# A change to a kernel

A Trainium2 kernel in Tile. Each change is traced through the code before it is run; then its result is given, and at the end why.

## The inputs

From the reference program:

~~~python
kernel_name = 'mk_gnn_resnorm_d4_gnn_r8_2e389d'
~~~

The reference program's inputs, by name, type and shape:

~~~text
x: float32 [12500, 32]
src: int32 [200000]
dst: int32 [200000]
edge_attr_10: float32 [200000, 10]
edge_attr_3: float32 [200000, 3]
edge_attr_5: float32 [200000, 5]
edge_weight: float32 [200000]
edge_weight1: float32 [200000, 1]
L0_gnn_W: float32 [6, 8, 8]
L1_gnn_lambda_max: float32 [1]
L1_gnn_cheb_W: float32 [96, 32]
L1_gnn_cheb_b: float32 [32]
L1_gnn_gat_W_src: float32 [32, 32]
L1_gnn_gat_b_src: float32 [32]
L1_gnn_gat_W_dst: float32 [32, 32]
L1_gnn_gat_b_dst: float32 [32]
L1_gnn_gat_attn: float32 [1, 32]
L2_gnn_W1: float32 [10, 16]
L2_gnn_W2: float32 [16, 896]
~~~

## The kernel

This version passes the check below. Parts that the changes do not touch are left out, as marked.

~~~python
# ... lines 1 to 5 stand in the diff
from concourse.bass import ds
from concourse.masks import make_identity
from concourse._compat import with_exitstack
F32 = mybir.dt.float32
I32 = mybir.dt.int32
I16 = mybir.dt.int16
BF16 = mybir.dt.bfloat16
AF = mybir.ActivationFunctionType
ALU = mybir.AluOpType
AX = mybir.AxisListType
PSUM = bass.MemoryType.PSUM
DRAM = bass.MemoryType.DRAM
PE = mybir.EngineType.PE
DVE = mybir.EngineType.DVE
P = 128
N, E, D, M = 12500, 200000, 32, 8
NB = -(-N // P)
NP = NB * P
TAIL = N - (NB - 1) * P
U, GT = 4, 4
C = U * GT
NTICK = -(-E // (C * P))
NT = NTICK * C
NG = NTICK * GT
EP = NT * P
W = 2
NBW = NB + W
ST, DC, CH, PITCH, BF = 68, 6144, 3072, 13, 46
SA, KT = 10, 16
# ... lines 35 to 42 left out
class Graph:
    def __init__(self, ctx, tc, a):
        nc = self.nc = tc.nc
        self.tc, self.a = tc, a
        const = ctx.enter_context(tc.tile_pool(name="const", bufs=1))
        self.ident = const.tile([P, P], F32, name="ident")
        make_identity(nc, self.ident)
        self.identb = const.tile([P, P], BF16, name="identb")
        nc.vector.tensor_copy(self.identb, self.ident)
# ... lines 52 to 56 left out
        self.pw = const.tile([P, W], F32, name="pw")
        nc.gpsimd.iota(self.pw, pattern=[[P, W]], base=0, channel_multiplier=1,
                       allow_small_or_imprecise_dtypes=True)
        self.dstf = const.tile([P, NG, U], F32, name="dstf")
        self.b0 = const.tile([P, NG], F32, name="b0")
        self.bcur = const.tile([P, NG], F32, name="bcur")
        self.bi = const.tile([1, NG], I32, name="bi")
# ... lines 64 to 66 left out
        with tc.tile_pool(name="pre", bufs=1) as pre, \
                tc.tile_pool(name="preps", bufs=2, space=PSUM) as pps:
# ... lines 69 to 87 left out
            for k, o in ((0, self.b0), (1, span)):
                bc = pps.tile([P, NG], F32, name="bc")
                for c in range(4):
                    nc.tensor.matmul(bc[:, c * K:(c + 1) * K],
                                     mm[:, k * 4 + c:k * 4 + c + 1].to_broadcast([K, P]),
                                     self.ident[:K, :K], start=True, stop=True)
                nc.vector.tensor_copy(o, bc)
            widest = pre.tile([P, 1], F32, name="widest")
            nc.vector.tensor_reduce(widest, span, AX.X, ALU.max)
# ... lines 97 to 102 left out
    def over_edges(self, name, gathers, tiles, body, engines=(DVE,), before=None, dt=F32, unroll=2,
# ... lines 104 to 106 left out
        width, tdt = gathers[0].shape[1], gathers[0].dtype
        nc.vector.tensor_copy(self.bcur, self.b0)
        with tc.tile_pool(name=f"{name}_pipe", bufs=1) as pool, \
                tc.tile_pool(name=f"{name}_oh", bufs=ohbufs) as ohp, tc.For_i(0, self.rounds, 1):
            self.begin(self.bcur, before)
            nc.vector.tensor_scalar(self.bcur, self.bcur, float(W), float(NB), op0=ALU.add,
                                    op1=ALU.min)
            def load(pipe, s):
                idx = pipe.intermediate_tile([P, ng, C], I32, name="idx")
                nc.sync.dma_start(idx, a["ends"][ds(s, 1), :, 0:ng, :].rearrange("o p n c -> p (o n) c"))
                return idx
            def gather(pipe, s, idx):
                g = pipe.intermediate_tile([P, C, ng, width], tdt, name="g")
                for c in range(C):
                    for k, table in enumerate(gathers):
                        nc.gpsimd.indirect_dma_start(
                            out=g[:, c, k, :], out_offset=None, in_=table[:, :],
                            in_offset=bass.IndirectOffsetOnAxis(ap=idx[:, k, c:c + 1], axis=0))
                got = [g]
                for k, (shape, source) in enumerate(tiles):
                    t = pipe.intermediate_tile(shape, source(0).dtype, name=f"in{k}")
                    nc.sync.dma_start(t, source(s))
                    got.append(t)
                return tuple(got)
            def compute(pipe, s, got):
                g, *rest = got if isinstance(got, tuple) else (got,)
                def block(q, engines=engines):
                    return nc.values_load(self.bi[0:1, ds(s * GT + q, 1)], engines=engines,
                                          min_val=0, max_val=NB)
                def onehot(q):
                    return self.onehot(ohp, s * GT + q, dt)
                body(s, g, rest, block, onehot)
            tc.For_i_pipelined([load, gather, compute], 0, NTICK, 1, pool=pool, unroll=unroll,
                               staged_num_bufs=bufs)
    def begin(self, b, before=None):
        nc = self.nc
        nc.vector.tensor_copy(self.bi, b[0:1, :])
        nc.vector.scalar_tensor_tensor(
            self.rel, b[:, :, None].to_broadcast([P, NG, U]), -float(P), self.dstf,
# ... lines 146 to 152 stand in the diff
            src = one.tile([P, NT], I32, name="src")
            nc.sync.dma_start(src, a["src_col"])
# ... lines 155 to 162 stand in the diff
                if t >= NTICK:
# ... lines 164 to 174 stand in the diff
                    nc.sync.dma_start(i, source(t))
                    got.append(i)
                state[t] = got
    def block(self, k, after=(), engines=(DVE,)):
        with ExitStack() as stack:
            for i in after:
                stack.enter_context(self.tc.issue_after(i.ins))
            return self.nc.values_load(self.bi[0:1, ds(k, 1)], engines=engines, min_val=0, max_val=NB)
    def onehot(self, pool, k, dt):
        oh = pool.tile([P, U, W * P], dt, name="oh")
        for u in range(U):
            self.nc.vector.tensor_scalar(oh[:, u, :], self.iota if dt is F32 else self.iotab,
                                         self.relf[:, ds(k * U + u, 1)], None, op0=ALU.is_equal)
        return oh
    def add_to_nodes(self, psum, acc, b, oh, feat, width):
        nc = self.nc
        ps = psum.tile([P, W, width], F32, name="ps")
        for h in range(W):
            for u in range(U):
                nc.tensor.matmul(ps[:, h, :], oh[:, u, h * P:(h + 1) * P], feat(u),
                                 start=(u == 0), stop=(u == U - 1))
        to = acc[:, ds(b, W), 0:width]
        return nc.vector.tensor_tensor(to, to, ps, op=ALU.add)
class Counts:
    def __init__(self, ctx, tc, a, gr, dram):
        self.nc, self.tc, self.a, self.gr = tc.nc, tc, a, gr
        self.matrix = dram.tile([NP, 1 << PITCH], BF16, name="matrix")
        self.keyrow = dram.tile([NTICK, C * P], F32, name="keyrow")
        const = ctx.enter_context(tc.tile_pool(name="counts", bufs=1))
        self.flag = const.tile([1, 1], F32, name="flag")
        self.flagi = const.tile([1, 2], I32, name="flagi")
    def order(self, row16):
        nc, tc, a = self.nc, self.tc, self.a
        with tc.tile_pool(name="row", bufs=1) as rp, \
                tc.tile_pool(name="rowps", bufs=1, space=PSUM) as rps:
            dst = rp.tile([NTICK, C, P], I32, name="dst")
            nc.scalar.dma_start(dst.rearrange("s c e -> s (c e)"), a["dst_row"])
            src = rp.tile([NTICK, C, P], I32, name="src")
            nc.scalar.dma_start(src.rearrange("s c e -> s (c e)"), a["src_row"])
            r16 = rp.tile([NTICK, C * P], I16, name="r16")
            nc.vector.tensor_copy(r16, dst.rearrange("s c e -> s (c e)"))
            nc.scalar.dma_start(row16[:, :], r16)
            mn = rp.tile([NTICK, C], F32, name="mn")
            mx = rp.tile([NTICK, C], F32, name="mx")
            nc.vector.tensor_reduce(mn, dst, AX.X, ALU.min)
            nc.vector.tensor_reduce(mx, dst, AX.X, ALU.max)
            key = rp.tile([NTICK, C * P], I32, name="key")
            nc.vector.tensor_single_scalar(key, dst.rearrange("s c e -> s (c e)"), KEY - 1,
                                           op=ALU.bitwise_and)
            keyf = rp.tile([NTICK, C * P], F32, name="keyf")
            nc.vector.scalar_tensor_tensor(keyf, src.rearrange("s c e -> s (c e)"), float(KEY), key,
                                           op0=ALU.mult, op1=ALU.add)
            nc.scalar.dma_start(self.keyrow[:, :], keyf)
            nx = rp.tile([NTICK, 2 * C], F32, name="nx")
            nc.vector.memset(nx, 1.0e9)
            nc.vector.tensor_copy(nx[:, 0:C], mn)
            nc.sync.dma_start(nx[0:NTICK - 1, C:], mn[1:NTICK, :])
            mxn = rp.tile([NTICK, C], F32, name="mxn")
# ... lines 233 to 238 left out
            of = rp.tile([NTICK, 5], F32, name="of")
# ... lines 240 to 261 left out
            sums = rp.tile([NTICK, 1], F32, name="sums")
# ... lines 263 to 265 left out
            ps = rps.tile([1, 1], F32, name="ps")
# ... lines 267 to 272 left out
    def clear(self, s, zero):
        self.nc.scalar.dma_start(self.matrix[ds(s * P, P), 0:DC], zero)
    def build(self):
        nc, tc, a, gr = self.nc, self.tc, self.a, self.gr
        T0, T1 = SA * C, ST * C
        with tc.tile_pool(name="cnt", bufs=1) as one, tc.tile_pool(name="cntw", bufs=2) as work, \
                tc.tile_pool(name="cntps", bufs=1, space=PSUM) as psum:
            val = one.tile([P, T1], BF16, name="val")
            nc.vector.memset(val, 0.0)
            with tc.If(self.simple() > 0):
                src = one.tile([P, T1], I32, name="src")
# ... lines 284 to 290 left out
                at = one.tile([P, T1], I32, name="at")
# ... lines 292 to 311 left out
                def place(eq, others, tiles, sp):
# ... lines 313 to 326 left out
                    to = work.tile([P, k], I32, name=f"to{others}")
# ... lines 328 to 337 left out
                last = []
                for b in range((T1 - T0) // KT):
                    t = T0 + b * KT
                    row = work.tile([P, KT + 2, P], F32, name="row")
# ... lines 342 to 354 left out
                    for k in range(KT):
# ... lines 356 to 359 left out
                        else:
                            last = [i]
# ... lines 362 to 388 left out
            ps = psum.tile([1, P], F32, name="ps")
# ... lines 390 to 396 left out
def split3(nc, pool, name, y, shape, y3=None):
    *outer, n = shape
    if y3 is None:
        y3 = pool.tile([P, *outer, 3, n], BF16, name=f"{name}3")
    r = pool.tile([P, *outer, n], F32, name=f"{name}r")
    nc.scalar.copy(y3[:, :, 0, :], y)
    nc.vector.tensor_tensor(r, y, y3[:, :, 0, :], op=ALU.subtract)
    nc.scalar.copy(y3[:, :, 1, :], r)
    nc.vector.tensor_tensor(y3[:, :, 2, :], r, y3[:, :, 1, :], op=ALU.subtract)
    return y3
def layernorm(tc, x, add):
    nc = tc.nc
    with tc.tile_pool(name="ln", bufs=1) as pool:
# ... lines 410 to 426 left out
    to = table.rearrange("(b p) d -> p b d", p=P)
# ... lines 428 to 431 left out
def kernel_body(ctx: ExitStack, tc: tile.TileContext, a: dict, out: bass.AP):
    nc = tc.nc
    gr = Graph(ctx, tc, a)
    ident = gr.ident
    node = ctx.enter_context(tc.tile_pool(name="node", bufs=1))
    dram = ctx.enter_context(tc.tile_pool(name="tables", bufs=1, space=DRAM))
    tables = [dram.tile([NP, D], F32, name=f"table{k}") for k in range(2)]
# ... lines 439 to 441 left out
    counts = Counts(ctx, tc, a, gr, dram)
# ... lines 443 to 445 left out
    half = NB // 2
# ... lines 447 to 452 left out
    with tc.tile_pool(name="l0a", bufs=1) as outer:
        acc = outer.tile([P, NB, D + 1], F32, name="acc")
        with tc.tile_pool(name="l0", bufs=1) as one, tc.tile_pool(name="l0w", bufs=2) as work:
# ... lines 456 to 468 left out
                    ft = work.tile([P, C, F0], F32, name="ft")
# ... lines 470 to 552 left out
                src = one.tile([P, (NTICK - ST) * C], I32, name="src")
# ... lines 554 to 580 left out
                        pt = psum.tile([P, per, D], F32, name="pt", tag="ps")
# ... lines 582 to 602 left out
                        oh = ohp.tile([P, U, W * P], BF16, name="oh")
# ... lines 604 to 617 left out
                acc3 = one.tile([P, NBW, 3 * D], F32, name="acc3")
# ... lines 619 to 626 left out
    with tc.tile_pool(name="l1", bufs=1) as one, ExitStack() as after:
# ... lines 628 to 647 left out
        with tc.tile_pool(name="cheb", bufs=1) as cp:
            X = cp.tile([P, NB, 3 * D], F32, name="X")
# ... lines 650 to 652 left out
            for layer in range(2):
# ... lines 654 to 668 left out
                with tc.tile_pool(name=f"mm{layer}", bufs=3) as work, \
                        tc.tile_pool(name=f"mmps{layer}", bufs=2, space=PSUM) as psum:
                    for b in range(0, NB, 4):
                        n = min(4, NB - b)
                        pt = psum.tile([3 * D, 4, P], F32, name="pt")
# ... lines 674 to 677 left out
                        po = psum.tile([P, 4, D], F32, name="po")
# ... lines 679 to 683 left out
        att = after.enter_context(tc.tile_pool(name="att", bufs=1))
        fd3 = att.tile([P, NBW, 3, D], BF16, name="fd3")
        nc.vector.memset(fd3[:, NB:, :, :], 0.0)
        with tc.tile_pool(name="gmm", bufs=3) as work, \
                tc.tile_pool(name="gmmps", bufs=2, space=PSUM) as psum:
# ... lines 689 to 692 left out
                pt = psum.tile([D, 4, P], F32, name="pt")
# ... lines 694 to 697 left out
                po = psum.tile([P, 4, 2, D], F32, name="po")
# ... lines 699 to 708 left out
        acc3 = att.tile([P, NBW, 3 * (D + 1)], F32, name="acc3")
        nc.vector.memset(acc3, 0.0)
        ncol = att.tile([P, NG, W], F32, name="ncol")
        ncolf = ncol.rearrange("p g w -> p (g w)")
        sel = att.tile([3 * C, C, P], BF16, name="sel")
        with tc.tile_pool(name="selp", bufs=1) as sp:
# ... lines 715 to 718 left out
        def before(bcur):
# ... lines 720 to 722 left out
        def attend(name, over, deep):
            with tc.tile_pool(name=f"{name}w", bufs=2) as work, \
                    tc.tile_pool(name=f"{name}o", bufs=deep) as keep, \
                    tc.tile_pool(name=f"{name}pr", bufs=2, space=PSUM) as psr, \
                    tc.tile_pool(name=f"{name}pp", bufs=1, space=PSUM) as psp:
                last = []
                def prep(s, gx, row):
                    oht = keep.tile([P, GT, W, U * P], BF16, name="oht")
                    pf = work.tile([P, C, 3, D], F32, name="pf", bufs=1)
                    for q in range(GT):
                        for w in range(W):
                            i = nc.vector.tensor_scalar(
                                oht[:, q, w, :], row[:, q * U * P:(q + 1) * U * P],
                                ncolf[:, ds((s * GT + q) * W + w, 1)], None, op0=ALU.is_equal)
                        b = gr.block(s * GT + q, [i, *last], (PE,))
                        ps = psp.tile([P, U, 3 * D], F32, name="pf")
                        for u in range(U):
                            for w in range(W):
                                i = nc.tensor.matmul(
                                    ps[:, u, :], oht[:, q, w, u * P:(u + 1) * P],
                                    fd3[:, ds(b + w, 1)].rearrange("p o k d -> p (o k d)"),
                                    start=(w == 0), stop=(w == W - 1))
                        last[:] = [i] if isinstance(s, int) or q < GT - 1 else []
                        nc.scalar.copy(pf[:, q * U:(q + 1) * U],
                                       ps.rearrange("p u (k d) -> p u k d", k=3))
                    z = work.tile([P, C, D], F32, name="z", bufs=1)
                    nc.vector.tensor_tensor(z, pf[:, :, 0, :], pf[:, :, 1, :], op=ALU.add)
                    nc.vector.tensor_tensor(z, z, pf[:, :, 2, :], op=ALU.add)
                    nc.vector.tensor_tensor(z, z, gx, op=ALU.add)
                    nc.vector.scalar_tensor_tensor(z, z, 0.2, z, op0=ALU.mult, op1=ALU.max)
                    nc.vector.tensor_tensor(z, z, attn[:, None, :].to_broadcast([P, C, D]), op=ALU.mult)
                    lg = keep.tile([P, 1, C], F32, name="lg")
                    nc.vector.tensor_reduce(lg[:, 0, :], z, AX.X, ALU.add)
                    l3 = split3(nc, work, "l", lg, (1, C))
                    pt = psp.tile([3 * C, P], BF16, name="pt")
                    nc.tensor.transpose(pt, l3.rearrange("p o k c -> p (o k c)"), gr.identb)
                    lt = work.tile([3 * C, P], BF16, name="lt")
                    nc.scalar.copy(lt, pt)
                    return gx, oht, lg, lt
                def main(s, gx, oht, lg, lt):
                    mo = work.tile([P, GT * W, 1], F32, name="mo")
                    mw = work.tile([P, GT * W, 1], F32, name="mw")
                    for q in range(GT):
                        pr = psr.tile([P, U * P], F32, name="pr")
                        for u in range(U):
                            i = nc.tensor.matmul(pr[:, u * P:(u + 1) * P], sel[:, q * U + u, :], lt,
                                                 start=True, stop=True)
                        pen = work.tile([P, W, U * P], BF16, name="pen")
                        nc.scalar.activation(pen, oht[:, q], AF.Copy, scale=-LOW, bias=LOW)
                        b = gr.block(s * GT + q, [i])
                        here = mx[:, ds(b, W)]
                        nc.vector.tensor_copy(mo[:, q * W:(q + 1) * W, 0], here)
                        for w in range(W):
                            k = q * W + w
                            junk = work.tile([P, U * P], BF16, name="junk")
                            nc.vector.tensor_tensor_reduce(junk, pen[:, w, :], pr, 1.0, mo[:, k, :],
                                                           op0=ALU.add, op1=ALU.max,
                                                           accum_out=mw[:, k, :])
                        nc.vector.tensor_copy(here, mw[:, q * W:(q + 1) * W, 0])
                    return gx, oht, lg, mo, mw
                def post(s, gx, oht, lg, mo, mw):
# ... lines 784 to 796 left out
                    ft = work.tile([P, C, D + 1], F32, name="ft", bufs=1)
# ... lines 798 to 800 left out
                    f3 = split3(nc, work, "ft", ft, (C, D + 1))
                    for q in range(GT):
                        po = psp.tile([P, U, W * P], BF16, name="po")
# ... lines 804 to 807 left out
                        oh = work.tile([P, U, W * P], BF16, name="oh")
                        nc.scalar.copy(oh, po)
                        b = gr.block(s * GT + q, [i])
                        ps = psp.tile([P, W, 3 * (D + 1)], F32, name="ps", bufs=2)
# ... lines 812 to 816 left out
                        for w in range(W):
                            to = acc3[:, ds(b + w, 1), :].rearrange("p o f -> p (o f)")
# ... lines 819 to 826 left out
        with way.Else():
            attend("gl", lambda prep, main, post: gr.over_edges(
                "gatg", [tables[0]], [([P, C * P], rows_of)],
                lambda s, g, rest, block, onehot: post(s, *main(s, *prep(s, g[:, :, 0, :], *rest))),
                before=before, dt=BF16), 2)
# ... lines 832 to 837 left out
        nc.vector.tensor_tensor(h, acc3[:, 0:NB, 0:D], den[:, :, None].to_broadcast([P, NB, D]),
# ... lines 839 to 841 left out
    store_table(nc, tables[1], x)
    with tc.tile_pool(name="l2a", bufs=1) as outer:
        acc3 = outer.tile([P, NBW, 3 * D], F32, name="acc3")
        nc.vector.memset(acc3, 0.0)
        with tc.tile_pool(name="l2", bufs=1) as one:
# ... lines 847 to 849 left out
            R = P // U
            w1 = one.tile([U * 10, U, R], F32, name="w1")
# ... lines 852 to 854 left out
            with tc.tile_pool(name="w2p", bufs=1) as wp:
# ... lines 856 to 859 left out
                for u in range(U):
                    nc.sync.dma_start(w1[u * 10:(u + 1) * 10, u, 0:16], a["W1"])
                    for e in range(2):
                        for k, r in enumerate(((0, 2, 4), (1, 3, 6))[e]):
                            nc.sync.dma_start(wz[u * R + e * 16:u * R + (e + 1) * 16,
                                                 k * 8:(k + 1) * 8, :], a["W2i"][:, r])
                        nc.scalar.dma_start(rv[u * R:u * R + 16, e], a["W2"][:, 5 + e])
# ... lines 867 to 870 left out
                nc.vector.scalar_tensor_tensor(wv, rv[:, 1], -ve / 3.0, wv, op0=ALU.mult, op1=ALU.add)
            wzf = wz.rearrange("p o c -> p (o c)")
            wvf = wv.rearrange("p o i -> p (o i)")
            w1f = w1.rearrange("p u c -> p (u c)")
            xd3 = one.tile([P, NBW, 3, D], BF16, name="xd3")
            nc.vector.memset(xd3[:, NB:, :, :], 0.0)
            with tc.tile_pool(name="nv", bufs=1) as np_:
                split3(nc, np_, "xd", x, (NB, D), xd3[:, 0:NB])
                nv = np_.tile([P, NT, 3], F32, name="nv")
                nc.sync.dma_start(nv, a["vec_col"])
                nn = np_.tile([P, NT, 4], F32, name="nn")
                r = np_.tile([P, NT], F32, name="r")
                nc.scalar.dma_start(r, a["norm_col"])
                nc.vector.tensor_scalar(nn[:, :, 3], r, TANH_GAIN, None, op0=ALU.mult)
                sq = np_.tile([P, NT, 3], F32, name="sq")
                nc.scalar.activation(sq, nv, AF.Square)
                nc.vector.tensor_reduce(r, sq, AX.X, ALU.add)
                nc.scalar.activation(r, r, AF.Sqrt)
                nc.vector.reciprocal(r, r)
                nc.vector.tensor_tensor(nn[:, :, 0:3], nv, r[:, :, None].to_broadcast([P, NT, 3]),
                                        op=ALU.mult)
                nc.sync.dma_start(normal[:, :], nn.rearrange("p t j -> p (t j)"))
            ncol = one.tile([P, NG, W], F32, name="ncol")
            ncolf = ncol.rearrange("p g w -> p (g w)")
            def before(bcur):
# ... lines 896 to 1046 stand in the diff
        layernorm(tc, x, acc3[:, 0:NB, 0:D])
    with tc.tile_pool(name="l3s", bufs=1) as one:
        t = one.tile([P, NB, D], F32, name="t")
        y3 = one.tile([P, NB, 3, D], BF16, name="y3")
        with tc.tile_pool(name="sp3", bufs=1) as sp:
            store_table(nc, tables3[4], split3(nc, sp, "y", x, (NB, D), y3))
        sums("l3", tables3[4], y3, t)
        layernorm(tc, x, t)
    nc.sync.dma_start(out[0:(NB - 1) * P, :].rearrange("(b p) d -> p b d", p=P), x[:, :NB - 1, :])
    nc.sync.dma_start(out[(NB - 1) * P:N, :], x[:TAIL, NB - 1, :])
def _layout(i):
    import numpy as np
    def edges(v, pad):
        v = np.asarray(v)
        return np.concatenate([v, np.full((EP - E, *v.shape[1:]), pad, v.dtype)])
    def columns(v):
        return np.ascontiguousarray(v.reshape(NT, P, *v.shape[1:]).swapaxes(0, 1))
    def ticks(v):
        return np.ascontiguousarray(v.reshape(NTICK, C, P, *v.shape[1:]).swapaxes(1, 2))
    src, dst = edges(i["src"], 0), edges(i["dst"], NP - 1)
    vec = edges(i["edge_attr_3"], 1)
    w = np.asarray(i["L0_gnn_W"])
    w0 = np.zeros((F0, D + 1), w.dtype)
    scale = np.ones((F0, 1), w.dtype)
    w0[0:8, 0:8] = w[0]
# ... lines 1072 to 1082 left out
    w2_scale = np.zeros((U, 2, 16, 3), w.dtype)
# ... lines 1084 to 1088 left out
    return {
        "x": np.ascontiguousarray(i["x"]),
        "ends": np.ascontiguousarray(np.stack([ticks(src), ticks(dst)], 1).swapaxes(1, 2)),
        "dst_col": columns(dst),
        "src_col": columns(src),
        "dst_row": dst.reshape(NTICK, C * P),
        "src_row": src.reshape(NTICK, C * P),
        "sh": ticks(np.concatenate([edges(i["edge_weight1"], 0), vec, edges(i["edge_attr_5"], 0)], 1)),
        "vec_col": columns(vec),
        "norm_col": columns(edges(i["edge_weight"], 0)),
        "emb": np.ascontiguousarray(edges(i["edge_attr_10"], 0).reshape(NTICK, GT, U, P, 10)
                                    .transpose(0, 2, 4, 1, 3).reshape(NTICK, U * 10, GT, P)),
# ... lines 1101 to 1128 left out
~~~

## The check

Each version is built for the chip and then run in the instruction-level simulator with its race detector on. The run must end, and the outputs must be finite and agree with the reference within bounds. A version can fail by a data race, a semaphore race, a deadlock, NaN or inf, wrong values, a read of memory that it has not written, or a refusal by the build. The simulator fills memory that was never written with NaN and refuses most reads of bytes that still belong to an earlier tile. Tile gives a tile its slot at its first write; tiles of one tag take their slots in the order in which the code first writes them, while other ready work may be reordered; a deadlock over slots is found when the kernel is built.

## Change 1, to the kernel above

~~~diff
--- before.py
+++ after.py
@@ -1,5 +1,6 @@
 import math
 from contextlib import ExitStack, nullcontext
+from types import SimpleNamespace
 import concourse.bass as bass
 import concourse.tile as tile
 from concourse import mybir
@@ -146,7 +147,7 @@
             op0=ALU.mult, op1=ALU.add)
         if before is not None:
             before(b)
-    def straight_on(self, name, table, tiles, steps, order, before=None, between=None, bufs=2):
+    def straight_on(self, name, table, tiles, steps, order, before=None, bufs=2):
         nc, tc, a = self.nc, self.tc, self.a
         with tc.tile_pool(name=f"{name}_ix", bufs=1) as one, \
                 tc.tile_pool(name=f"{name}_rows", bufs=2) as rows:
@@ -155,8 +156,6 @@
             self.begin(self.b0, before)
             state = {}
             for t in range(NTICK + len(steps)):
-                if between is not None:
-                    between.clear()
                 for k in order:
                     if 0 <= t - 1 - k < NTICK:
                         state[t - 1 - k] = steps[k](t - 1 - k, *state[t - 1 - k])
@@ -164,11 +163,9 @@
                     continue
                 g = rows.tile([P, C, table.shape[1]], table.dtype, name="g", bufs=bufs)
                 for c in range(C):
-                    with tc.issue_after(between[c]) if between else nullcontext():
-                        nc.gpsimd.indirect_dma_start(
-                            out=g[:, c, :], out_offset=None, in_=table[:, :],
-                            in_offset=bass.IndirectOffsetOnAxis(ap=src[:, t * C + c:t * C + c + 1],
-                                                                axis=0))
+                    nc.gpsimd.indirect_dma_start(
+                        out=g[:, c, :], out_offset=None, in_=table[:, :],
+                        in_offset=bass.IndirectOffsetOnAxis(ap=src[:, t * C + c:t * C + c + 1], axis=0))
                 got = [g]
                 for k, (shape, source, n) in enumerate(tiles):
                     i = rows.tile(shape, source(0).dtype, name=f"in{k}", bufs=n)
@@ -896,151 +893,242 @@
                 for w in range(W):
                     nc.vector.tensor_scalar(ncol[:, :, w], bcur, float(P), gr.pw[:, w:w + 1],
                                             op0=ALU.mult, op1=ALU.add)
-            def gated(name, over):
-                with tc.tile_pool(name=f"{name}w", bufs=2) as work, \
-                        tc.tile_pool(name=f"{name}v", bufs=1) as work1, \
-                        tc.tile_pool(name=f"{name}oh", bufs=2 * GT) as ohp, \
-                        tc.tile_pool(name=f"{name}pw", bufs=2, space=PSUM) as psw, \
-                        tc.tile_pool(name=f"{name}pp", bufs=1, space=PSUM) as psp:
-                    products, last = [], []
-                    def prep(s, g, row, emb, n):
-                        oht = work1.tile([P, GT, W, U * P], BF16, name="oht")
-                        xe = work1.tile([P, C, D], F32, name="xe")
-                        ohs = []
-                        for q in range(GT):
-                            if q % 2 == 0:
-                                xd = work1.tile([P, 2 * U, 3, D], F32, name="xd")
-                            for w in range(W):
-                                i = nc.vector.tensor_scalar(
-                                    oht[:, q, w, :], row[:, q * U * P:(q + 1) * U * P],
-                                    ncolf[:, ds((s * GT + q) * W + w, 1)], None, op0=ALU.is_equal)
-                            b = gr.block(s * GT + q, [i, *last], (PE,))
-                            ps = psp.tile([P, U, 3 * D], F32, name="pd")
+            class Gated:
+                def __init__(self, ctx, name):
+                    self.work = ctx.enter_context(tc.tile_pool(name=f"{name}w", bufs=2))
+                    self.work1 = ctx.enter_context(tc.tile_pool(name=f"{name}v", bufs=1))
+                    self.ohp = ctx.enter_context(tc.tile_pool(name=f"{name}oh", bufs=2 * GT + 3))
+                    self.psw = ctx.enter_context(tc.tile_pool(name=f"{name}pw", bufs=2, space=PSUM))
+                    self.psp = ctx.enter_context(tc.tile_pool(name=f"{name}pp", bufs=1, space=PSUM))
+                def start(self, s, g, row, emb, n):
+                    t = SimpleNamespace(s=s, g=g, row=row, emb=emb, n=n, oht=[None] * GT, oh=[None] * GT,
+                                        pw=[None] * PAIRS, p=[None] * PAIRS, vs=[None] * PAIRS)
+                    t.xe = self.work1.tile([P, C, D], F32, name="xe")
+                    t.z = self.work1.tile([P, C, 32], F32, name="z")
+                    t.xk = self.work.tile([P, C, 3, 2, M], F32, name="xk")
+                    t.pr = self.work1.tile([P, C, 2, M, 3], F32, name="pr")
+                    return t
+                def nodes(self, t, q):
+                    t.oht[q] = self.work.tile([P, W, U * P], BF16, name="oht", bufs=3)
+                    for w in range(W):
+                        nc.vector.tensor_scalar(
+                            t.oht[q][:, w, :], t.row[:, q * U * P:(q + 1) * U * P],
+                            ncolf[:, ds((t.s * GT + q) * W + w, 1)], None, op0=ALU.is_equal)
+                def own(self, t, q):
+                    b = gr.block(t.s * GT + q, (), (PE,))
+                    ps = self.psp.tile([P, U, 3 * D], F32, name="pd")
+                    for u in range(U):
+                        for w in range(W):
+                            nc.tensor.matmul(ps[:, u, :], t.oht[q][:, w, u * P:(u + 1) * P],
+                                             xd3[:, ds(b + w, 1)].rearrange("p o k d -> p (o k d)"),
+                                             start=(w == 0), stop=(w == W - 1))
+                    if q % 2 == 0:
+                        t.xd = self.work1.tile([P, 2 * U, 3, D], F32, name="xd")
+                    at = (q % 2) * U
+                    nc.scalar.copy(t.xd[:, at:at + U], ps.rearrange("p u (k d) -> p u k d", k=3))
+                    po = self.psp.tile([P, U, W * P], BF16, name="po")
+                    for u in range(U):
+                        for w in range(W):
+                            nc.tensor.transpose(po[:, u, w * P:(w + 1) * P],
+                                                t.oht[q][:, w, u * P:(u + 1) * P], gr.identb)
+                    t.oh[q] = self.ohp.tile([P, U, W * P], BF16, name="oh")
+                    nc.scalar.copy(t.oh[q], po)
+                def rows(self, t, half):
+                    o = t.xe[:, half * 2 * U:(half + 1) * 2 * U, :]
+                    nc.vector.tensor_tensor(o, t.xd[:, :, 0, :], t.xd[:, :, 1, :], op=ALU.add)
+                    nc.vector.tensor_tensor(o, o, t.xd[:, :, 2, :], op=ALU.add)
+                def split(self, t, e, part):
+                    of = (t.g, t.xe)[e]
+                    xv = of[:, :, M:].rearrange("p c (m j) -> p c m j", j=3)
+                    if part == 0:
+                        nc.scalar.copy(t.z[:, :, e * M:(e + 1) * M], of[:, :, 0:M])
+                    elif part == 1:
+                        nc.scalar.copy(t.xk[:, :, :, e, :], xv.rearrange("p c m j -> p c j m"))
+                    else:
+                        nc.vector.tensor_tensor(t.pr[:, :, e], xv, t.n[:, :, None, 0:3]
+                                                .to_broadcast([P, C, M, 3]), op=ALU.mult)
+                def along(self, t):
+                    nc.vector.tensor_reduce(t.z[:, :, 16:32], t.pr.rearrange("p c e m j -> p c (e m) j"),
+                                            AX.X, ALU.add)
+                def turn(self, t):
+                    t.zT = self.work.tile([P, GT, P], F32, name="zT")
+                    pt = self.psp.tile([P, GT, P], F32, name="pt")
+                    for q in range(GT):
+                        nc.tensor.transpose(pt[:, q, :],
+                                            t.z[:, q * U:(q + 1) * U, :].rearrange("p u i -> p (u i)"),
+                                            ident)
+                    nc.scalar.copy(t.zT, pt)
+                def hidden_rows(self, t):
+                    t.hT = self.work.tile([P, GT, P], F32, name="hT")
+                    pt = self.psp.tile([P, GT, P], F32, name="pt")
+                    nc.tensor.matmul(pt.rearrange("p q e -> p (q e)"), w1f,
+                                     t.emb.rearrange("p q e -> p (q e)"), start=True, stop=True)
+                    nc.scalar.activation(t.hT, pt, AF.Relu)
+                def hidden(self, t):
+                    t.h = self.work.tile([P, GT, U, R], F32, name="h")
+                    pt = self.psp.tile([P, GT, P], F32, name="pt")
+                    for q in range(GT):
+                        nc.tensor.matmul(pt[:, q, :], t.emb[:, q, :], w1f, start=True, stop=True)
+                    nc.scalar.activation(t.h.rearrange("p q u c -> p q (u c)"), pt, AF.Relu)
+                def weights(self, t, i):
+                    q, v = i // 2, i % 2 * 2
+                    if i == 0:
+                        t.r = self.work.tile([P, C, 48], F32, name="r")
+                    t.pw[i] = pw = self.psw.tile([P, 2, 512], F32, name="pw")
+                    for k in range(2):
+                        rows = slice((v + k) * R, (v + k + 1) * R)
+                        nc.tensor.matmul(pw[:, k, 0:384], t.zT[rows, q, :], wzf[rows, :],
+                                         start=True, stop=True)
+                    for k in range(2):
+                        rows = slice((v + k) * R, (v + k + 1) * R)
+                        nc.tensor.matmul(pw[:, k, 384:512], t.hT[rows, q, :], wvf[rows, :],
+                                         start=True, stop=True)
+                def times_h(self, t, i):
+                    q, v = i // 2, i % 2 * 2
+                    t.p[i] = self.work.tile([P, 2, 48, 16], F32, name="p", bufs=3)
+                    nc.vector.tensor_tensor(
+                        t.p[i][:, :, 0:24, :], t.pw[i][:, :, 0:384].rearrange("p k (o c) -> p k o c", c=16),
+                        t.h[:, q, v:v + 2, None, 0:16].to_broadcast([P, 2, 24, 16]), op=ALU.mult)
+                    t.vs[i] = self.work.tile([P, 2, 128], F32, name="vs")
+                    nc.scalar.copy(t.vs[i], t.pw[i][:, :, 384:512])
+                def times_x(self, t, i):
+                    for k in range(2):
+                        nc.gpsimd.tensor_tensor(
+                            t.p[i][:, k, 24:48, :].rearrange("p (k o) i -> p k o i", k=3),
+                            t.vs[i][:, k].rearrange("p (o i) -> p o i", i=16)[:, None]
+                            .to_broadcast([P, 3, 8, 16]),
+                            t.xk[:, 2 * i + k].rearrange("p k e m -> p k (e m)")[:, :, None, :]
+                            .to_broadcast([P, 3, 8, 16]), op=ALU.mult)
+                def add_up(self, t, i):
+                    nc.vector.tensor_reduce(t.r[:, 2 * i:2 * i + 2, :], t.p[i], AX.X, ALU.add)
+                def tanh(self, t):
+                    t.th = self.work1.tile([P, C, 16], F32, name="th")
+                    nc.scalar.activation(t.th, t.r[:, :, 0:16], AF.Tanh)
+                    t.ft = self.work1.tile([P, C, D], F32, name="ft")
+                    nc.scalar.copy(t.ft[:, :, 0:M], t.th[:, :, 0:M])
+                def features(self, t):
+                    fv = t.ft[:, :, M:].rearrange("p c (o k) -> p c o k", k=3)
+                    nc.vector.tensor_tensor(fv, t.r[:, :, 16:24, None].to_broadcast([P, C, M, 3]),
+                                            t.n[:, :, None, 0:3].to_broadcast([P, C, M, 3]), op=ALU.mult)
+                    nc.vector.tensor_tensor(fv, fv, t.r[:, :, 24:48].rearrange("p c (k o) -> p c o k", k=3),
+                                            op=ALU.add)
+                    nc.vector.tensor_tensor(fv, fv, t.th[:, :, M:, None].to_broadcast([P, C, M, 3]),
+                                            op=ALU.mult)
+                    nc.vector.tensor_tensor(t.ft, t.ft, t.n[:, :, 3:4].to_broadcast([P, C, D]), op=ALU.mult)
+                def part(self, t, k):
+                    if k == 0:
+                        t.f3 = self.work1.tile([P, C, 3, D], BF16, name="f3")
+                        nc.scalar.copy(t.f3[:, :, 0, :], t.ft)
+                    elif k == 1:
+                        t.fr = self.work1.tile([P, C, D], F32, name="fr")
+                        nc.vector.tensor_tensor(t.fr, t.ft, t.f3[:, :, 0, :], op=ALU.subtract)
+                    elif k == 2:
+                        nc.scalar.copy(t.f3[:, :, 1, :], t.fr)
+                    else:
+                        nc.vector.tensor_tensor(t.f3[:, :, 2, :], t.fr, t.f3[:, :, 1, :], op=ALU.subtract)
+                def sums(self, t, half):
+                    t.ps = self.psp.tile([P, 2, W, 3 * D], F32, name="ps")
+                    for k in range(2):
+                        q = 2 * half + k
+                        for w in range(W):
                             for u in range(U):
-                                for w in range(W):
-                                    nc.tensor.matmul(
-                                        ps[:, u, :], oht[:, q, w, u * P:(u + 1) * P],
-                                        xd3[:, ds(b + w, 1)].rearrange("p o k d -> p (o k d)"),
-                                        start=(w == 0), stop=(w == W - 1))
-                            at = (q % 2) * U
-                            nc.scalar.copy(xd[:, at:at + U], ps.rearrange("p u (k d) -> p u k d", k=3))
-                            po = psp.tile([P, U, W * P], BF16, name="po")
-                            for u in range(U):
-                                for w in range(W):
-                                    i = nc.tensor.transpose(po[:, u, w * P:(w + 1) * P],
-                                                            oht[:, q, w, u * P:(u + 1) * P], gr.identb)
-                            last[:] = [i] if isinstance(s, int) or q < GT - 1 else []
-                            oh = ohp.tile([P, U, W * P], BF16, name="oh")
-                            nc.scalar.copy(oh, po)
-                            ohs.append(oh)
-                            if q % 2:
-                                o = xe[:, (q - 1) * U:(q + 1) * U, :]
-                                nc.vector.tensor_tensor(o, xd[:, :, 0, :], xd[:, :, 1, :], op=ALU.add)
-                                nc.vector.tensor_tensor(o, o, xd[:, :, 2, :], op=ALU.add)
-                        z = work1.tile([P, C, 32], F32, name="z")
-                        xk = work.tile([P, C, 3, 2, M], F32, name="xk")
-                        pr = work1.tile([P, C, 2, M, 3], F32, name="pr")
-                        for e, of in ((0, g), (1, xe)):
-                            xv = of[:, :, M:].rearrange("p c (m j) -> p c m j", j=3)
-                            nc.scalar.copy(z[:, :, e * M:(e + 1) * M], of[:, :, 0:M])
-                            nc.scalar.copy(xk[:, :, :, e, :], xv.rearrange("p c m j -> p c j m"))
-                            nc.vector.tensor_tensor(pr[:, :, e], xv, n[:, :, None, 0:3]
-                                                    .to_broadcast([P, C, M, 3]), op=ALU.mult)
-                        nc.vector.tensor_reduce(z[:, :, 16:32], pr.rearrange("p c e m j -> p c (e m) j"),
-                                                AX.X, ALU.add)
-                        zT = work.tile([P, GT, P], F32, name="zT")
-                        pt = psp.tile([P, GT, P], F32, name="pt")
-                        for q in range(GT):
-                            nc.tensor.transpose(pt[:, q, :],
-                                                z[:, q * U:(q + 1) * U, :].rearrange("p u i -> p (u i)"),
-                                                ident)
-                        nc.scalar.copy(zT, pt)
-                        hT = work.tile([P, GT, P], F32, name="hT")
-                        pt = psp.tile([P, GT, P], F32, name="pt")
-                        nc.tensor.matmul(pt.rearrange("p q e -> p (q e)"), w1f,
-                                         emb.rearrange("p q e -> p (q e)"), start=True, stop=True)
-                        nc.scalar.activation(hT, pt, AF.Relu)
-                        h = work.tile([P, GT, U, R], F32, name="h")
-                        pt = psp.tile([P, GT, P], F32, name="pt")
-                        for q in range(GT):
-                            nc.tensor.matmul(pt[:, q, :], emb[:, q, :], w1f, start=True, stop=True)
-                        nc.scalar.activation(h.rearrange("p q u c -> p q (u c)"), pt, AF.Relu)
-                        return n, ohs, zT, hT, h, xk
-                    def main(s, n, ohs, zT, hT, h, xk):
-                        r = work.tile([P, C, 48], F32, name="r")
-                        for q in range(GT):
-                            for v in range(0, U, 2):
-                                pw = psw.tile([P, 2, 512], F32, name="pw")
-                                for k in range(2):
-                                    rows = slice((v + k) * R, (v + k + 1) * R)
-                                    nc.tensor.matmul(pw[:, k, 0:384], zT[rows, q, :], wzf[rows, :],
-                                                     start=True, stop=True)
-                                for k in range(2):
-                                    rows = slice((v + k) * R, (v + k + 1) * R)
-                                    nc.tensor.matmul(pw[:, k, 384:512], hT[rows, q, :], wvf[rows, :],
-                                                     start=True, stop=True)
-                                p = work.tile([P, 2, 48, 16], F32, name="p", bufs=3)
-                                nc.vector.tensor_tensor(
-                                    p[:, :, 0:24, :],
-                                    pw[:, :, 0:384].rearrange("p k (o c) -> p k o c", c=16),
-                                    h[:, q, v:v + 2, None, 0:16].to_broadcast([P, 2, 24, 16]),
-                                    op=ALU.mult)
-                                vs = work.tile([P, 2, 128], F32, name="vs", bufs=3)
-                                nc.scalar.copy(vs, pw[:, :, 384:512])
-                                for k in range(2):
-                                    c = q * U + v + k
-                                    i = nc.gpsimd.tensor_tensor(
-                                        p[:, k, 24:48, :].rearrange("p (k o) i -> p k o i", k=3),
-                                        vs[:, k].rearrange("p (o i) -> p o i", i=16)[:, None]
-                                        .to_broadcast([P, 3, 8, 16]),
-                                        xk[:, c].rearrange("p k e m -> p k (e m)")[:, :, None, :]
-                                        .to_broadcast([P, 3, 8, 16]), op=ALU.mult)
-                                    products.append(i.ins)
-                                nc.vector.tensor_reduce(r[:, q * U + v:q * U + v + 2, :], p, AX.X,
-                                                        ALU.add)
-                        return n, ohs, r
-                    def post(s, n, ohs, r):
-                        th = work1.tile([P, C, 16], F32, name="th")
-                        nc.scalar.activation(th, r[:, :, 0:16], AF.Tanh)
-                        ft = work1.tile([P, C, D], F32, name="ft")
-                        fv = ft[:, :, M:].rearrange("p c (o k) -> p c o k", k=3)
-                        nc.vector.tensor_tensor(fv, r[:, :, 16:24, None].to_broadcast([P, C, M, 3]),
-                                                n[:, :, None, 0:3].to_broadcast([P, C, M, 3]),
-                                                op=ALU.mult)
-                        nc.vector.tensor_tensor(fv, fv,
-                                                r[:, :, 24:48].rearrange("p c (k o) -> p c o k", k=3),
-                                                op=ALU.add)
-                        nc.vector.tensor_tensor(fv, fv, th[:, :, M:, None].to_broadcast([P, C, M, 3]),
-                                                op=ALU.mult)
-                        nc.scalar.copy(ft[:, :, 0:M], th[:, :, 0:M])
-                        i = nc.vector.tensor_tensor(ft, ft, n[:, :, 3:4].to_broadcast([P, C, D]),
-                                                    op=ALU.mult)
-                        f3 = split3(nc, work1, "ft", ft, (C, D))
-                        for q in range(GT):
-                            b = gr.block(s * GT + q, [i])
-                            gr.add_to_nodes(psp, acc3, b, ohs[q],
-                                            lambda u: f3[:, q * U + u].rearrange("p k d -> p (k d)"),
-                                            3 * D)
-                    over(products, prep, main, post)
+                                nc.tensor.matmul(t.ps[:, k, w, :], t.oh[q][:, u, w * P:(w + 1) * P],
+                                                 t.f3[:, q * U + u].rearrange("p k d -> p (k d)"),
+                                                 start=(u == 0), stop=(u == U - 1))
+                def add(self, t, q):
+                    to = acc3[:, ds(gr.block(t.s * GT + q), W), :]
+                    nc.vector.tensor_tensor(to, to, t.ps[:, q % 2], op=ALU.add)
+            PAIRS = C // 2
             def loads(t):
                 return (row16[ds(t, 1), :].to_broadcast([P, C * P]),
                         a["emb"][ds(t, 1)].rearrange("o k q e -> k (o q) e"),
                         normal[:, ds(t * (C * 4), C * 4)].rearrange("p (c j) -> p c j", j=4))
             shapes = ([P, C * P], [U * 10, GT, P], [P, C, 4])
-            def straight(products, prep, main, post):
-                gr.straight_on("l2", tables[1],
-                               [(shapes[k], lambda t, k=k: loads(t)[k], (2, 2, 4)[k]) for k in range(3)],
-                               [prep, main, post], (2, 0, 1), before, products)
-            def looped(products, prep, main, post):
+            def looped(do):
                 def body(s, g, rest, block, onehot):
-                    post(s, *main(s, *prep(s, g[:, :, 0, :], *rest)))
+                    t = do.start(s, g[:, :, 0, :], *rest)
+                    for q in range(GT):
+                        do.nodes(t, q)
+                        do.own(t, q)
+                        if q % 2:
+                            do.rows(t, q // 2)
+                    for e in range(2):
+                        for k in range(3):
+                            do.split(t, e, k)
+                    do.along(t)
+                    do.turn(t)
+                    do.hidden_rows(t)
+                    do.hidden(t)
+                    for i in range(PAIRS):
+                        do.weights(t, i)
+                        do.times_h(t, i)
+                        do.times_x(t, i)
+                        do.add_up(t, i)
+                    do.tanh(t)
+                    do.features(t)
+                    for k in range(4):
+                        do.part(t, k)
+                    for half in range(2):
+                        do.sums(t, half)
+                        for k in range(2):
+                            do.add(t, 2 * half + k)
                 gr.over_edges("l2g", [tables[1]],
                               [(shapes[k], lambda t, k=k: loads(t)[k]) for k in range(3)],
                               body, before=before, dt=BF16, unroll=2)
-            with tc.If(counts.good > 0) as way:
-                gated("l2s", straight)
-            with way.Else():
-                gated("l2l", looped)
+            def straight(do):
+                with tc.tile_pool(name="l2ix", bufs=1) as ixp, tc.tile_pool(name="l2in", bufs=2) as inp:
+                    src = ixp.tile([P, NT], I32, name="src")
+                    nc.sync.dma_start(src, a["src_col"])
+                    gr.begin(gr.b0, before)
+                    ticks, got = {}, {}
+                    def call(s, what, *args):
+                        if 0 <= s < NTICK:
+                            getattr(do, what)(ticks[s], *args)
+                    beside = (
+                        ((1, "nodes", 0), (1, "hidden_rows"), (-1, "tanh"), (-2, "add", 2), (-2, "add", 3)),
+                        ((-1, "features"), (1, "own", 0), (1, "nodes", 1)),
+                        ((-1, "part", 0), (1, "own", 1), (1, "nodes", 2), (1, "split", 0, 2)),
+                        ((1, "split", 0, 0), (-1, "part", 1), (1, "rows", 0), (1, "own", 2), (1, "nodes", 3)),
+                        ((-1, "part", 2), (1, "split", 0, 1), (1, "own", 3)),
+                        ((-1, "part", 3), (1, "hidden"), (1, "rows", 1)),
+                        ((1, "split", 1, 2), (1, "along"), (1, "split", 1, 0), (1, "split", 1, 1),
+                         (-1, "sums", 0)),
+                        ((1, "turn"), (-1, "add", 0), (-1, "add", 1), (-1, "sums", 1)))
+                    with tc.manual_schedule():
+                        for s in range(-2, NTICK + 2):
+                            new = s + 2
+                            if new < NTICK:
+                                g = inp.tile([P, C, D], F32, name="g")
+                                got[new] = [g]
+                                for k in range(3):
+                                    o = inp.tile(shapes[k], loads(0)[k].dtype, name=f"in{k}",
+                                                 bufs=(2, 2, 4)[k])
+                                    nc.sync.dma_start(o, loads(new)[k])
+                                    got[new].append(o)
+                            if 0 <= s + 1 < NTICK:
+                                ticks[s + 1] = do.start(s + 1, *got.pop(s + 1))
+                            for i in range(PAIRS):
+                                if i + 1 < PAIRS:
+                                    call(s, "weights", i + 1)
+                                call(s, "times_h", i)
+                                if new < NTICK:
+                                    for c in (2 * i, 2 * i + 1):
+                                        at = new * C + c
+                                        nc.gpsimd.indirect_dma_start(
+                                            out=g[:, c, :], out_offset=None, in_=tables[1][:, :],
+                                            in_offset=bass.IndirectOffsetOnAxis(ap=src[:, at:at + 1], axis=0))
+                                call(s, "times_x", i)
+                                if i:
+                                    call(s, "add_up", i - 1)
+                                else:
+                                    call(s - 1, "add_up", PAIRS - 1)
+                                for d, what, *args in beside[i]:
+                                    call(s + d, what, *args)
+                            call(s + 1, "weights", 0)
+            with tc.If(counts.good > 0) as way, ExitStack() as arm:
+                straight(Gated(arm, "l2s"))
+            with way.Else(), ExitStack() as arm:
+                looped(Gated(arm, "l2l"))
         for k in (1, 2):
             nc.vector.tensor_tensor(acc3[:, :, 0:D], acc3[:, :, 0:D],
                                     acc3[:, :, k * D:(k + 1) * D], op=ALU.add)
~~~

### Trace

1. The diff, in order.
   - Imports: `SimpleNamespace` added.
   - `straight_on`: loses `between` and its `issue_after` around the gathers.
   - `gated` becomes class `Gated` with methods. Tag `oht` moves to bufs=3 per group, `oh` takes `bufs=2 * GT + 3`, and `vs` takes 2 in place of 3. `ps` now holds two groups in one bank.
   - `looped(do)`: calls the methods in sequence.
   - `straight(do)`: a hand-made order under `tc.manual_schedule()`, with its own pools `l2ix` and `l2in`, gathers spread between pairs, and the table `beside`.

2. Constants: C=16, GT=4, NTICK=ceil(200000/2048)=98, PAIRS=8. The loop runs s=-2..99. Tick T is loaded at s=T-2, prepared at s=T-1 (d=1), multiplied at s=T, finished at s=T+1 (d=-1), and its last two adds come at s=T+2 (d=-2). First trip s=-2: only loads and gathers of tick 0, since -1 and -2 fail `0 <= s < NTICK`. Last trip s=99: d=-2 gives tick 97, `add 2` and `add 3`. Every tick is therefore reached. `weights 0` comes from `call(s + 1, "weights", 0)` at the end of the preceding trip, and it also creates `t.r`. `add_up 7` runs at i=0 of the next trip, ahead of `tanh` in `beside[0]`. Names are set before use.

3. Is the removal of `between` in `straight_on` harmful? It ordered gathers behind products for issue timing. The gathers write tile `g` and read `src` and the table; Tile derives those dependencies from the accesses, so data order does not depend on it. Closed.

4. Do inputs outlive their slots? `g` has 2: tick T is gathered at s=T-2 and read at s=T-1, and T+2 is written at s=T. Row and emb behave likewise with 2. `n` has 4: its last read by T is `features` at s=T+1 (i=1), while T+4 loads at s=T+2. Closed.

5. PSUM: `pw` is [2,512] fp32, two banks, times 2 = 4 banks. `pd` is 1536 B, `po` 4·256·2=2048 B, `pt` 2048 B, `ps` 2·2·96·4=1536 B, one bank each: 8 in all, the limit. `ps` holds four groups on disjoint columns, each run start to stop before the next opens. The Trainium skill says a first matmul clears bits, not data, so finished groups keep their sums. No DMA or GpSimd operand is in PSUM: `times_x` reads `vs` and `xk` and writes `p`, all in SBUF.

6. Single-slot tags under the new order. `xd`: `own 0` at i=1, `own 1` at i=2, `rows 0` at i=3 ahead of `own 2` in the same entry, `rows 1` at i=5. `xe`, `z`, `pr`: written i=2..6, last read by `turn` at i=7, rewritten a trip later. `pt`: i=0, 5, 7, each evacuated inside its method. `ps`: `sums 0` at i=6, `add 0`, `add 1` at i=7, then `sums 1`; `add 2`, `add 3` at i=0 of the next trip. `ft`: written i=0, read until i=3. `f3`: written i=2..5, read by `sums` at i=6, 7. All release before the next first write.

7. Multi-slot tags. `oht` with 3: `nodes q+1` follows `own q`, at most two live. `p` with 3: `add_up i-1` follows `times_h i`, two live. `vs` with 2: `times_x i` comes before `times_h i+1`. `xk`, `zT`, `hT`, `h`, `r` with 2: each spans at most into the trip in which the next tick's copy is written, two live. These fit.

8. Tag `oh`, `bufs=2 * GT + 3` = 11. Tick T's four are written by `nc.scalar.copy(t.oh[q], po)` in `own`, at s=T-1, i=1, 2, 3, 4. They are read only by `sums`, `t.oh[q][:, u, ...]`: q=0, 1 at s=T+1, i=6, and q=2, 3 at i=7. How many are live at s=T+1 just after i=4? With T=0, s=1:
   - tick 0: four, written at s=-1, not yet read (`sums 0` is at i=6);
   - tick 1: four, written at s=0;
   - tick 2: `own 0` at i=1 is the ninth, `own 1` at i=2 the tenth, `own 2` at i=3 the eleventh, `own 3` at i=4 the twelfth.

   Twelve tiles stand against 11 slots. The first slot to come free is tick 0's `oh[0]`, released by `sums(tick 0, 0)`, two steps later in the code.

9. Could the engines pass each other so that `sums` runs anyway? The test is by queue order. ScalarE stands at the `oh[3]` copy of i=4 and needs PE to finish tick 0's `sums 0` at i=6. PE reaches that only after `weights(6)` (issued at i=5), `hidden`, and `weights(7)` (issued at i=6). `weights(6)` needs `pw[4]` free: its ScalarE reader `nc.scalar.copy(t.vs[4], ...)` is ahead of the blocked copy, so it passes. `weights(7)` needs the slot of `pw[5]`, read by `nc.scalar.copy(t.vs[5], ...)` at i=5, which lies behind the blocked copy on ScalarE, a strict FIFO by the Trainium skill. PE therefore waits for ScalarE and ScalarE for PE. The circle closes.

10. Would a scheduler reorder out of it? The whole loop sits in `with tc.manual_schedule():`, whose purpose in this code is to keep the written order. Tiles of one tag also take slots in code order, and with all eleven slots held `oh[3]` of tick 2 has no other slot to borrow. The slot request comes before its release in the fixed order, a condition visible at build time.

11. The other arm: `looped` uses each `oh` within its own trip, four live (at most eight with overlap), so 11 serve it. It does not remove the stall, because both arms of the `If` are built.

12. SBUF growth: `oh` +3·2048 B, `oht` 8192 to 6144 B, `vs` -1024 B, net +3072 B. The full total cannot be formed from the printed lines.

13. Weighing: operand legality, PSUM and the other tags hold. The shortage in `oh` arises at s=1 in every build, independent of timing or data, and comes before any run. The forecast is a deadlock over slots, found when the kernel is built.

Verdict before the run: it deadlocks (chance of passing: 4 in 100).

### Result

The version deadlocked.

~~~text
DeadlockException: Deadlock detected!
Tile oh_97213 (needed by I-97214, InstTensorCopy from kernel.py::935) is waiting for a slot of tag 'oh' (without tag= or offset=, a tile's tag is its name) of pool 'l2soh' (bufs=11); all of that tag's slots are held by oh_96460, oh_96500, oh_96545, oh_96586, oh_96715, oh_96767, oh_96824, oh_96877, oh_97046, oh_97100, oh_97159.
Tile pw_97243 (needed by I-97244, InstMatmult from kernel.py::980) is waiting for a slot of tag 'pw' (without tag= or offset=, a tile's tag is its name) of pool 'l2spw' (bufs=2); all of that tag's slots are held by pw_97164, pw_97215.
Tile in0_97763 (needed by I-97764, InstDMACopy from kernel.py::1106) is waiting for a slot of tag 'in0' (without tag= or offset=, a tile's tag is its name) of pool 'l2in' (bufs=2); all of that tag's slots are held by in0_96955, in0_97348.
If the tiles on a line above must be live at the same time, raise bufs= for their tag or give some of them another tag.
  line 1213, in kernel: with tile.TileContext(nc) as tc:
~~~

## Trying a fix

Step 8 of the trace found this fault: `oh_97213` is the twelfth tile of its count, and the eleven holders fill `bufs=11` of `l2soh`. The `pw_97243` line is the circle of step 9, and `in0_97763` waits behind it. The tag needs twelve slots.

~~~diff
--- before.py
+++ after.py
@@ -898,5 +898,5 @@
                     self.work = ctx.enter_context(tc.tile_pool(name=f"{name}w", bufs=2))
                     self.work1 = ctx.enter_context(tc.tile_pool(name=f"{name}v", bufs=1))
-                    self.ohp = ctx.enter_context(tc.tile_pool(name=f"{name}oh", bufs=2 * GT + 3))
+                    self.ohp = ctx.enter_context(tc.tile_pool(name=f"{name}oh", bufs=3 * GT))
                     self.psw = ctx.enter_context(tc.tile_pool(name=f"{name}pw", bufs=2, space=PSUM))
                     self.psp = ctx.enter_context(tc.tile_pool(name=f"{name}pp", bufs=1, space=PSUM))
~~~

Twelve slots hold three ticks of four. `sums 1` at i=7 has read all four of the oldest tick before `own 0` of the next trip asks for a slot, so no thirteenth is needed. The recount of `pw`, `p`, `vs`, `oht`, `ps` and the `in` tags finds no other shortage. The cost is 2048 B more per partition in each arm; the SBUF total rests on left-out lines, which is the main risk left. Chance of passing: 86 in 100.

The patched version was refused by the build.

~~~text
ValueError: Not enough space for pool "l2in" with 17 kb per partition, max_allocated=0 in MemoryType.SB. There was 15.46875 kb per partition left
  Pool allocated at kernel.py:1079
  line 1214, in kernel: kernel_body(tc, a, out)
~~~

### A second try, on top of the first

The first try's cause stands, but its patch fell short: the twelfth `oh` slot adds 2048 B, and `l2in` finds 15.46875 kb. Its 17 kb are `g` 4096 B, `in0` 8192 B, `in1` 4096 B and `in2` 1024 B. With eleven slots 17.46875 kb were left, which fits. The repair here can therefore keep eleven slots and release one before `own 3` asks for it. `sums 0` reads `oh[0]` and `oh[1]` of the oldest tick and can run right after `part 3` at i=5; `own 3` can follow it there, ahead of `rows 1`. Reordering `beside` costs no SBUF, whereas a twelfth slot needs space taken from another tag, such as `p`.

~~~diff
--- before.py
+++ after.py
@@ -898,5 +898,5 @@
                     self.work = ctx.enter_context(tc.tile_pool(name=f"{name}w", bufs=2))
                     self.work1 = ctx.enter_context(tc.tile_pool(name=f"{name}v", bufs=1))
-                    self.ohp = ctx.enter_context(tc.tile_pool(name=f"{name}oh", bufs=3 * GT))
+                    self.ohp = ctx.enter_context(tc.tile_pool(name=f"{name}oh", bufs=2 * GT + 3))
                     self.psw = ctx.enter_context(tc.tile_pool(name=f"{name}pw", bufs=2, space=PSUM))
                     self.psp = ctx.enter_context(tc.tile_pool(name=f"{name}pp", bufs=1, space=PSUM))
@@ -1090,8 +1090,7 @@
                         ((-1, "part", 0), (1, "own", 1), (1, "nodes", 2), (1, "split", 0, 2)),
                         ((1, "split", 0, 0), (-1, "part", 1), (1, "rows", 0), (1, "own", 2), (1, "nodes", 3)),
-                        ((-1, "part", 2), (1, "split", 0, 1), (1, "own", 3)),
-                        ((-1, "part", 3), (1, "hidden"), (1, "rows", 1)),
-                        ((1, "split", 1, 2), (1, "along"), (1, "split", 1, 0), (1, "split", 1, 1),
-                         (-1, "sums", 0)),
+                        ((-1, "part", 2), (1, "split", 0, 1)),
+                        ((-1, "part", 3), (-1, "sums", 0), (1, "own", 3), (1, "hidden"), (1, "rows", 1)),
+                        ((1, "split", 1, 2), (1, "along"), (1, "split", 1, 0), (1, "split", 1, 1)),
                         ((1, "turn"), (-1, "add", 0), (-1, "add", 1), (-1, "sums", 1)))
                     with tc.manual_schedule():
~~~

Before `sums 0` eleven `oh` tiles are live; it releases two, `own 3` makes ten, and `sums 1` leaves eight. `ps` is free, since `add 3` ran at i=0, and `f3` is complete after `part 3`. `rows 1` still follows `own 3` and precedes the splits of i=6; `oht` keeps at most three live. Pool sizes return to those that the first build accepted. What remains is a fault that neither build reached, such as a race seen only in the run. Chance of passing: 88 in 100.

The patched version passed the check.

The patch cures the fault for the check, though it was not run on a chip. The pass confirms that eleven `oh` slots suffice in the new order. It gives up part of the written order: `own 3` now follows `sums 0` and sits in the same entry as `rows 1`. Step 7 counts two live `p` tiles against three slots, so a slot of `p` could likely pay for a twelfth `oh`; neither try tested that.

## Why change 1 failed

The rule comes from the code and the messages: in a kept order, a write that finds no free slot of its tag must wait for a release. The order deadlocks when that release waits in turn, in its own queue or through other engines, for the stalled instruction. A slot for each tile live at once in the written order avoids the deadlock. The earlier kernel ran its steps in the order `(2, 0, 1)`, so `post` released a tick before `prep` took slots, and `bufs=2 * GT` sufficed.

The first try showed a second limit: pools open together must also fit in SBUF, so a slot added to one can leave too little for a pool allocated later.

On a chip. The build stops while the instructions are being ordered, so no program exists and nothing reaches a chip.

The trace in hindsight. The forecast of a slot deadlock was right and for the real cause. Steps 8 and 9 decided it: the count against the slots, and the `pw` wait.

Step 6 has two slips that change nothing. "last read by `turn`" holds for `z` only: `xe` is last read by `split` and `pr` by `along`, both at i=6. "`ft`: written i=0" omits the writes of `features` at i=1.

Step 10 took the meaning of `manual_schedule` from its use in the code; the result bears it out. Step 12 left the space total open, and it came to matter: the failing version stopped on slots, but the first patch did not fit. The patched version keeps the pool sizes of the failing version.

To carry over. When a hand-ordered pipeline moves the producer of one tick ahead of the last reader of an older tick inside a trip, count the tiles of each tag live at that point in written order against its `bufs`, and check whether the releasing instruction waits for the stalled one, in the same queue or through waits between engines. Where space is short and the reader's inputs are ready earlier, moving the reader ahead of the producer can mend the count without a new slot.
